# A change to a kernel

A Trainium2 kernel in raw Bass. Each change is traced through the code before it is run; then its result is given, and at the end why.

## The inputs

From the reference program:

~~~python
kernel_name = 'mk_adj_preln_d2_adj_r2_e0e623'
~~~

The reference program's inputs, by name, type and shape:

~~~text
x: float32 [3327, 256]
adj: float32 [3327, 3327]
L0_gnn_W_sa: float32 [256, 256]
L0_gnn_a_sa: float32 [1, 512]
L0_gnn_W_gcnb: float32 [256, 256]
L0_gnn_b_gcnb: float32 [256]
L0_gnn_Wa: float32 [1, 512]
L0_gnn_ba: float32 [1]
L0_gnn_Wb: float32 [1, 512]
L0_gnn_bb: float32 [1]
L1_gnn_weight: float32 [256, 256]
L1_gnn_bias: float32 [256]
L1_gnn_node_w: float32 [256, 1]
L1_gnn_edge_w: float32 [256, 256]
~~~

## The kernel

This version passes the check below. Parts that the changes do not touch are left out, as marked.

~~~python
from contextlib import ExitStack
import concourse.bass as bass
from concourse import mybir
from concourse.alu_op_type import AluOpType as ALU
ACT = mybir.ActivationFunctionType
F32, F16, BF16, U32, I32 = mybir.dt.float32, mybir.dt.float16, mybir.dt.bfloat16, mybir.dt.uint32, mybir.dt.int32
X, XY = mybir.AxisListType.X, mybir.AxisListType.XY
P = 128
BANK = 512
H_SCALE = 16.0
W_TOP = 64.0
OUT_SCALE = 1.0 / 16.0
UNSCALE = 1.0 / (H_SCALE * W_TOP * OUT_SCALE)
G_SCALE = 1024.0
MASKED = 1.0e30
# ... lines 16 to 24 left out
def build(nc, x, adj, W_sa, a_sa, W_gcnb, b_gcnb, Wa, ba, Wb, bb, weight, bias, node_w, edge_w, out):
    N, D = x.shape
    KC = D // P
    T = -(-N // P)
    NP = T * P
    TAIL = N - (T - 1) * P
    assert D == 256 and T % 2 == 0 and 0 < TAIL < P
    CHUNKS = [(c, min(BANK, NP - c)) for c in range(0, NP, BANK)]
    NCH = len(CHUNKS)
    CV = D + 2
    BPB = BANK // P
    GROUPS_T = [(g, min(2 * BPB, T - g)) for g in range(0, T, 2 * BPB)]
# ... lines 37 to 44 stand in the diff
    SB = 4
    assert PAIRS % 2 == 1 and PAIRS > 2 * SB
    with ExitStack() as ctx:
        def sb(name, shape, dt=F32):
            return ctx.enter_context(nc.sbuf_tensor(name, shape, dt))
        def sem(name):
            return ctx.enter_context(nc.semaphore(name))
        xres = sb("xres", [P, T, D])
        ident = sb("ident", [P, P])
# ... lines 54 to 65 left out
        rstd = sb("rstd", [P, T])
        tmp_t = sb("tmp_t", [P, T])
        tmp_n = sb("tmp_n", [P, T])
        shift = sb("shift", [P, T])
# ... lines 70 to 74 left out
        nodes = sb("nodes", [P, T])
# ... lines 76 to 89 left out
        hn = [slb[:, 0:RB * D].rearrange("p (b d) -> p b d", b=RB),
# ... lines 91 to 102 left out
        raw = [adjt[:, :, :].bitcast(F16).rearrange("p b n -> p (b n)"), wide[:, 0:2 * NP]]
        mask_all = [m.bitcast(BF16) for m in raw]
        masks = [m.rearrange("p (u m i) -> p m u i", u=2, i=P) for m in mask_all]
        scores = [m[:, :, :].rearrange("p b n -> p (b n)").rearrange("p (m u i) -> p m u i", u=2, i=P)
                  for m in (chain, adjr)]
        ehl16 = ehl[:, :, :].bitcast(F16)
        num = ehl16.rearrange("p b (q t i) -> p b q t i", q=2, i=P)
        rows_t = ehl16.rearrange("p q (k n) -> p q k n", k=KC)
        chain_t = chain[:, :, :].rearrange("p b (t i) -> p b t i", i=P)
        run_max = slb[:, 0:BANK]
# ... lines 113 to 115 left out
        smr = chain[0:6, 1, :]
        def col(n):
            return cvec[:, n:n + 1]
        srmin, nmx, nmx_all, gbias, zmax, zmax_all, zsum, zsum_all, zinv, l1scale, lnb, fac, lowest = map(col, range(13))
        adj_turned = nc.dram_tensor("adj_turned", [T, P, NP], F16, kind="Internal").ap()
        sl_row = nc.dram_tensor("sl_row", [1, NP], F32, kind="Internal").ap()
        tb = [ctx.enter_context(nc.psum_tensor(f"turn{k}", [P, BANK], F32)) for k in range(4)]
        acc_a = [ctx.enter_context(nc.psum_tensor(f"acc_a{b}", [P, BANK], F32)) for b in range(2)]
        acc_b = [ctx.enter_context(nc.psum_tensor(f"acc_b{b}", [P, BANK], F32)) for b in range(2)]
        sc_bank, mx_bank, bc_bank = tb, acc_a[0], acc_a[1]
        edge_bank = [[acc_a[0], acc_a[1]], [tb[2], tb[3]]]
        y_bank, v_bank = tb, acc_a + acc_b
        tb16 = [bank[:, :].bitcast(F16) for bank in tb]
        pad_zero = sem("pad_zero")
        x_loaded = [sem(f"x_loaded{n}") for n in range(len(X_PARTS))]
        cast_ok = sem("cast_ok")
        w_pow2 = sem("w_pow2")
        w_loaded, b_loaded = sem("w_loaded"), sem("b_loaded")
        adj_ready = [sem(f"adj_ready{b}") for b in range(2)]
        adj_pad = sem("adj_pad")
        ident_ok = sem("ident_ok")
        pool_sum = sem("pool_sum")
        u_ok = sem("u_ok")
# ... lines 139 to 145 stand in the diff
        rows_lo = sem("rows_lo")
        small_done = sem("small_done")
        nmx_ok = sem("nmx_ok")
        g_ok = sem("g_ok")
        cols_ok = sem("cols_ok")
        gcol_ok = sem("gcol_ok")
        small_mm, small_out = sem("small_mm"), sem("small_out")
        sl_stored = sem("sl_stored")
        slb_ok = sem("slb_ok")
# ... lines 155 to 177 left out
        supp_hi = sem("supp_hi")
        supp_lo = sem("supp_lo")
        z_ok = sem("z_ok")
# ... lines 181 to 184 left out
        adj_saved = [sem(f"adj_saved{b}") for b in range(2)]
        raw_loaded = [sem(f"raw_loaded{b}") for b in range(2)]
        mb_ok = sem("mb_ok")
        sc_mm = sem("sc_mm")
        scan_ok = sem("scan_ok")
        mx_ok = sem("mx_ok")
        mxt_mm = sem("mxt_mm")
        negm_ok = sem("negm_ok")
        bc_mm = sem("bc_mm")
# ... lines 194 to 200 stand in the diff
        o_ok = sem("o_ok")
        stored = sem("stored")
        vec_mark, pool_mark = sem("vec_mark"), sem("pool_mark")
        adj_rows = adj[:, :]
        def split_product(pe, psum, parts_l, parts_r, start=True, stop=True):
            n = len(parts_l[0])
            for i, (a, c) in enumerate((a, c) for k in range(n) for a, c in
                                       ((parts_l[0][k], parts_r[0][k]), (parts_l[0][k], parts_r[1][k]),
                                        (parts_l[1][k], parts_r[0][k]))):
# ... lines 210 to 213 left out
        def blocks(k):
            return range(k * BPB, min((k + 1) * BPB, T))
        block = ctx.enter_context(nc.Block())
        @block.sync
        def _(sp):
# ... lines 219 to 221 left out
            for n, (t, m) in enumerate(X_PARTS):
                m = min(m, T - 1 - t)
                sp.dma_start(xres[:, t:t + m, :],
                             x[t * P:(t + m) * P, :].rearrange("(t p) d -> p t d", p=P)).then_inc(x_loaded[n], 16)
            sp.wait_ge(pad_zero, 1)
            sp.dma_start(xres[0:TAIL, T - 1, :], x[body:N, :]).then_inc(x_loaded[-1], 16)
            sp.wait_ge(w_loaded, 16 * W_LOADS)
            def load(t, b, rows=P):
                sp.dma_start(adjr[0:rows, b, 0:N], adj_rows[bass.ds(t * P, rows), :]).then_inc(adj_ready[b], 16)
            def save(t, b):
                sp.wait_ge(turn_out, NG * (t + 1))
                sp.dma_start(adj_turned[bass.ds(t, 1), :, :].squeeze(),
# ... lines 234 to 238 left out
            sp.wait_ge(small_out, NCH)
            sp.dma_start(sl_row[:, :], smr[5:6, :]).then_inc(sl_stored, 16)
# ... lines 241 to 244 left out
            with sp.Fori(0, T - 7, 2) as t0:
                for b in range(2):
                    save(t0 + b, b)
                    sp.wait_ge(cast_ok, t0 + b + 3)
                    load(t0 + b + 4, b)
# ... lines 250 to 257 left out
            def load_raw(q, par):
                sp.dma_start(raw[par].rearrange("p (u n) -> p u n", u=2),
                             adj_turned[bass.ds(2 * q, 2), :, :].rearrange("u p n -> p u n")).then_inc(raw_loaded[par], 16)
# ... lines 261 to 265 left out
            sp.wait_ge(edge_mm, KC * NCH)
            load_raw(1, 1)
            with sp.Fori(2, PAIRS - 2, 2) as q0:
                for par in range(2):
                    sp.wait_ge(scan_ok, PAIRS * (q0 + par - 1))
                    load_raw(q0 + par, par)
            sp.wait_ge(scan_ok, PAIRS * (PAIRS - 2))
            load_raw(PAIRS - 1, 0)
        @block.gpsimd
        def _(pool):
# ... lines 276 to 283 left out
            nc.gpsimd.partition_all_reduce(amax_all[:, :], amax[:, :], P, bass.bass_isa.ReduceOp.max).then_inc(pool_sum, 1)
# ... lines 285 to 289 left out
            for n, (c, w) in enumerate(SPLITS):
                nc.gpsimd.tensor_scalar(whi[:, :, c:c + w], wall[:, :, c:c + w], 1.0, 0.0, ALU.mult, ALU.add).then_inc(w_hi, 1)
                pool.wait_ge(w_hi, n + 1)
                nc.gpsimd.tensor_tensor(wlo[:, :, c:c + w], wall[:, :, c:c + w], whi[:, :, c:c + w],
                                        ALU.subtract).then_inc(w_split, 1)
            def cast(t, b, first=False):
# ... lines 296 to 299 left out
                nc.gpsimd.tensor_scalar(adj16[:, :], adjr[:, b, :], 1.0, 0.0, ALU.mult, ALU.add).then_inc(cast_ok, 1)
# ... lines 301 to 303 left out
            nc.gpsimd.partition_all_reduce(nmx_all, nmx, P, bass.bass_isa.ReduceOp.max).then_inc(pool_sum, 1)
            def low(t, b, first):
                pool.wait_ge(num_hi, t + 1)
                if not first:
                    pool.wait_ge(v_done, t - 1)
                nc.gpsimd.tensor_tensor(num[:, b, 1], chain_t[:, b], num[:, b, 0], ALU.subtract).then_inc(num_lo, 1)
            cast(1, 1)
            low(0, 0, True)
            cast(2, 0)
            low(1, 1, True)
            cast(3, 1)
            with pool.Fori(2, T - 3, 2) as t0:
                for b in range(2):
                    low(t0 + b, b, False)
# ... lines 318 to 323 stand in the diff
            pool.wait_ge(zmax_in, 1)
            nc.gpsimd.partition_all_reduce(zmax_all, zmax, P, bass.bass_isa.ReduceOp.max).then_inc(pool_sum, 1)
            pool.wait_ge(zexp_ok, 1)
            nc.gpsimd.partition_all_reduce(zsum_all, zsum, P, bass.bass_isa.ReduceOp.add).then_inc(pool_sum, 1)
# ... lines 328 to 339 stand in the diff
                          allow_slow_non_contiguous=True).then_inc(w_loaded, 16)
            for q in range(2):
                for n, g in enumerate((Wa, Wb)):
                    act.dma_start(wall[:, :, SM + 2 * q + n:SM + 2 * q + n + 1],
                                  g[0:1, q * D:(q + 1) * D].rearrange("o (k p) -> p k o", p=P),
                                  allow_slow_non_contiguous=True).then_inc(w_loaded, 16)
                act.dma_start(arow[:, q, :], a_sa[0, q * D:(q + 1) * D].partition_broadcast(P)).then_inc(w_loaded, 16)
            act.dma_start(bg[:, :], b_gcnb.partition_broadcast(P)).then_inc(b_loaded, 16)
# ... lines 348 to 374 stand in the diff
                                     scale=OUT_SCALE).then_inc(y_hi_ok, 1)
            with act.Fori(0, T // RB * RB - RB + 1, RB) as t0:
                for b in range(RB):
                    y_high(t0 + b, b)
            for t in range(T // RB * RB, T):
                y_high(t, t % RB)
            act.wait_ge(g_ok, 1)
            nc.scalar.activation(gcol[:, :], sm[:, :, 4], ACT.Exp, bias=gbias, scale=-0.01).then_inc(gcol_ok, 1)
            nc.scalar.activation(eps_col[:, :], sm[:, :, 5], ACT.Exp, bias=gbias, scale=0.01).then_inc(gcol_ok, 1)
            act.wait_ge(gcol_ok, 3)
            def v_high(t, b):
                act.wait_ge(v_mm, t + 1)
                nc.scalar.activation(v_hi[:, bass.ds(t, 1), 0:D].squeeze(), v_bank[b][:, 0:D], ACT.Copy,
                                     scale=tmp_t[:, bass.ds(t, 1)]).then_inc(v_hi_ok, 1)
            def gate_tanh(t, b):
                act.wait_ge(gate_in, t + 1)
                nc.scalar.activation(tg[:, b, :], gates[:, b, :], ACT.Tanh, scale=0.5).then_inc(gate_out, 1)
            def mix_tanh(t, b):
                act.wait_ge(mix_in, t + 1)
                nc.scalar.activation(act_out[:, b, :], mix[:, b, :], ACT.Tanh, scale=0.5).then_inc(mix_out, 1)
            def expo(t, b):
                act.wait_ge(relu_ok, t + 1)
                nc.scalar.activation(chain[:, b, :], chain[:, b, :], ACT.Exp, scale=-0.99).then_inc(exp_ok, 1)
            def turned(t, b, g, early=False):
# ... lines 399 to 404 left out
                nc.scalar.activation(adj_t[:, b, m:m + n].rearrange("p t i -> p (t i)"), tb16[g][:, 0:n * P],
                                     ACT.Copy).then_inc(turn_out, 1)
            def numer_high(t, b, early=False):
# ... lines 408 to 410 left out
                nc.scalar.activation(num[:, b, 0], chain_t[:, b], ACT.Copy).then_inc(num_hi, 1)
# ... lines 412 to 415 left out
            def v_highs(start, end):
                with act.Fori(start, end - RB + 1, RB) as t0:
                    for b in range(RB):
                        v_high(t0 + b, b)
# ... lines 420 to 429 left out
            with act.Fori(2, T - 1, 2) as t0:
                for b in range(2):
                    t = t0 + b
                    gate_tanh(t - 2, b)
                    expo(t, b)
                    turned(t, b, 0)
                    turned(t, b, 1)
                    mix_tanh(t - 2, b)
                    turned(t, b, 2)
                    turned(t, b, 3)
# ... lines 440 to 470 stand in the diff
                    act.wait_ge(edge_mm, KC * k + m + 1)
                    nc.scalar.activation(eh_t[0][:, m, bass.ds(c, w)], edge_bank[par][m][:, 0:w], ACT.Copy,
                                         scale=OUT_SCALE).then_inc(edge_hi, 1)
            with act.Fori(0, NCH - 2, 2) as k0:
                for par in range(2):
                    edge_high(k0 + par, (k0 + par) * BANK, BANK, par)
            edge_high(NCH - 1, *CHUNKS[-1], 0)
            act.wait_ge(zneg_ok, 1)
            nc.scalar.activation(nodes[:, :], nodes[:, :], ACT.Exp, bias=zmax_all, accum_out=zsum).then_inc(zexp_ok, 1)
            def make_mask(q, par):
                act.wait_ge(raw_loaded[par], 8 * (q - par) + 16)
                nc.scalar.activation(mask_all[par], raw[par], ACT.Identity, bias=lowest, scale=MASKED).then_inc(mb_ok, 1)
            def numer(t, u, par, first=False):
# ... lines 484 to 486 left out
                nc.scalar.activation(num[:, u, 0], scores[par][:, :, u, :], ACT.Exp, bias=lnb,
                                     scale=l1scale).then_inc(p_hi, 1)
                act.wait_ge(p_hi, t + 1)
                nc.scalar.activation(scores[par][:, :, u, :], scores[par][:, :, u, :], ACT.Exp, bias=lnb,
                                     scale=l1scale).then_inc(expd, 1)
            def store(t):
                act.wait_ge(o_ok, t + 1)
                act.dma_start(out[bass.ds(t * P, P), :], xres[:, bass.ds(t, 1), :].squeeze()).then_inc(stored, 16)
            def pair(p, par, first=False, masks_left=True):
                numer(2 * p, 0, par, first)
                if masks_left:
                    make_mask(p + 2, par)
                if not first:
                    store(2 * p - 2)
# ... lines 501 to 508 stand in the diff
                    pair(p0 + n, 1 - n)
            pair(PAIRS - 2, 1, masks_left=False)
            pair(PAIRS - 1, 0, masks_left=False)
            store(T - 2)
            act.wait_ge(o_ok, T)
            act.dma_start(out[(T - 1) * P:N, :], xres[0:TAIL, T - 1, :]).then_inc(stored, 16)
            act.wait_ge(stored, 16 * T)
        @block.vector
        def _(vec):
# ... lines 518 to 526 left out
            v.memset(xres[96:P, T - 1, :], 0.0).then_inc(pad_zero, 1)
            step(v.memset(lnb, LN_EXP_SCALE))
            step(v.memset(lowest, -MASKED))
            step(v.memset(wall[:, :, WCOLS - 1:WCOLS], 0.0))
            def x_stats(n):
                t, m = X_PARTS[n]
                vec.wait_ge(x_loaded[n], 16 if n + 1 < len(X_PARTS) else 32)
                for b in range(m):
                    v.bn_stats(stats[:, t + b, :], xres[:, t + b, :]).then_inc(st_ok, 1)
# ... lines 536 to 538 left out
            for k in range(KC):
                for q, c in ((1, U_R), (0, U_L)):
                    v.tensor_tensor_reduce(out=scrap[:, q], in0=wall[:, k, SA:SA + D], in1=arow[:, q, :], scale=1.0,
                                           scalar=0.0, op0=ALU.mult, op1=ALU.add, accum_out=wall[:, k, c:c + 1]).then_inc(u_ok, 1)
# ... lines 543 to 548 left out
            def norm_steps(a, z):
                st = stats[:, a:z, :]
                me, te, va, rs, sh = (m[:, a:z] for m in (mean, tmp_n, var, rstd, shift))
                free(v.tensor_tensor(me, st[:, :, 1], st[:, :, 4], ALU.add))
                free(v.tensor_tensor(va, st[:, :, 2], st[:, :, 5], ALU.add))
                step(v.tensor_tensor(te, st[:, :, 1], st[:, :, 4], ALU.subtract))
                yield
                free(v.tensor_scalar(va, va, 1.0 / D, EPS_LN, ALU.mult, ALU.add))
                step(v.scalar_tensor_tensor(out=te, in0=te, scalar=0.25, in1=te, op0=ALU.mult, op1=ALU.mult))
                step(v.tensor_tensor(va, va, te, ALU.add))
                yield
                step(v.tensor_scalar(rs.bitcast(I32), va.bitcast(I32), -0.5, RSQRT_BITS, ALU.mult, ALU.add))
                for scale in (1.0, 1.0, H_SCALE):
                    step(v.scalar_tensor_tensor(out=te, in0=rs, scalar=-0.5 * scale, in1=rs, op0=ALU.mult, op1=ALU.mult))
                    yield
                    step(v.tensor_tensor(te, te, va, ALU.mult))
# ... lines 565 to 574 stand in the diff
                                       in0=tb[b][:, 0:D].rearrange("p (k n) -> p k n", k=KC), scalar=0.0,
                                       in1=rows_t[:, 0, :, bass.ds(t * P, P)], op0=ALU.max,
# ... lines 577 to 582 stand in the diff
            step(v.reciprocal(wscale[:, :], pow2[:, :]))
            step(v.tensor_scalar(wscale[:, :], wscale[:, :], W_TOP, None, ALU.mult))
            v.nop().then_inc(w_pow2, 1)
# ... lines 586 to 604 stand in the diff
            step(v.tensor_scalar(nmx, srmin, -1.0, None, ALU.mult))
            v.nop().then_inc(nmx_ok, 1)
            def y_low(t, b):
                vec.wait_ge(y_hi_ok, t + 1)
                v.scalar_tensor_tensor(out=y_lo[:, bass.ds(t, 1), 0:D].squeeze(), in0=y_bank[b][:, 0:D],
                                       scalar=OUT_SCALE, in1=y_hi[:, bass.ds(t, 1), 0:D].squeeze(),
                                       op0=ALU.mult, op1=ALU.subtract).then_inc(y_lo_ok, 1)
            with vec.Fori(0, T // RB * RB - RB + 1, RB) as t0:
                for b in range(RB):
                    y_low(t0 + b, b)
# ... lines 615 to 618 left out
            v.nop().then_inc(g_ok, 1)
# ... lines 620 to 622 left out
            step(v.tensor_tensor(y_lo[:, :, D:D + 2], sm[:, :, 0:2], y_hi[:, :, D:D + 2], ALU.subtract))
            v.nop().then_inc(cols_ok, 1)
            vec.wait_ge(gcol_ok, 2)
            step(v.tensor_scalar(tmp_t[:, :], gcol[:, :], OUT_SCALE, None, ALU.mult))
            v.nop().then_inc(gcol_ok, 1)
            def sums(t, b):
                v.tensor_tensor(chain_t[:, b], slb[:, bass.ds(t * P, P)].unsqueeze(1).broadcast_to([P, T, P]),
                                srt[:, :].unsqueeze(2).broadcast_to([P, T, P]), ALU.add).then_inc(sum_ok, 1)
# ... lines 631 to 633 left out
            def v_low(t, b):
                vec.wait_ge(v_hi_ok, t + 1)
                v.scalar_tensor_tensor(out=v_lo[:, bass.ds(t, 1), 0:D].squeeze(), in0=v_bank[b][:, 0:D],
                                       scalar=tmp_t[:, bass.ds(t, 1)], in1=v_hi[:, bass.ds(t, 1), 0:D].squeeze(),
                                       op0=ALU.mult, op1=ALU.subtract).then_inc(v_lo_ok, 1)
            def v_lows(start, end):
                with vec.Fori(start, end - RB + 1, RB) as t0:
                    for b in range(RB):
                        v_low(t0 + b, b)
# ... lines 643 to 652 left out
            def finish_a(t, b):
                vec.wait_ge(v_done, t + 1)
                v.scalar_tensor_tensor(out=gates[:, b, :], in0=acc_a[b][:, D:D + 2], scalar=unsc[:, G_SM:G_SM + 1],
                                       in1=rab[:, bass.ds(t, 1), :].squeeze(), op0=ALU.mult, op1=ALU.add).then_inc(gate_in, 1)
                v.tensor_scalar(den[:, b, 0:1], acc_b[b][:, D:D + 1], eps_col[:, bass.ds(t, 1)], None,
                                ALU.add).then_inc(fin, 1)
                v.scalar_tensor_tensor(out=mix[:, b, :], in0=acc_a[b][:, 0:D], scalar=unsc[:, G_GC:G_GC + 1],
                                       in1=bg[:, :], op0=ALU.mult, op1=ALU.add).then_inc(fin, 1)
                vec.wait_ge(fin, FIN * t + 1)
                v.reciprocal(den[:, b, 1:2], den[:, b, 0:1]).then_inc(fin, 1)
            def finish_b(t, b):
                vec.wait_ge(gate_out, t + 1)
                v.tensor_scalar(tg[:, b, :], tg[:, b, :], 0.5, 0.5, ALU.mult, ALU.add).then_inc(fin, 1)
                vec.wait_ge(fin, FIN * t + 4)
                v.tensor_scalar(den[:, b, 2:3], tg[:, b, 0:1], den[:, b, 1:2], fac, ALU.mult, ALU.mult).then_inc(fin, 1)
                v.tensor_scalar(mix[:, b, :], mix[:, b, :], tg[:, b, 1:2], None, ALU.mult).then_inc(fin, 1)
                vec.wait_ge(fin, FIN * t + 6)
                v.scalar_tensor_tensor(out=mix[:, b, :], in0=acc_b[b][:, 0:D], scalar=den[:, b, 2:3],
                                       in1=mix[:, b, :], op0=ALU.mult, op1=ALU.add).then_inc(mix_in, 1)
            def finish_c(t, b):
                vec.wait_ge(mix_out, t + 1)
                v.tensor_scalar(act_out[:, b, :], act_out[:, b, :], 0.5, 0.5, ALU.mult, ALU.add).then_inc(fin, 1)
                vec.wait_ge(fin, FIN * t + 7)
                xt = xres[:, bass.ds(t, 1), :].squeeze()
                v.tensor_tensor(xt, act_out[:, b, :], xt, ALU.add).then_inc(fin, 1)
                vec.wait_ge(fin, FIN * t + 8)
                v.bn_stats(stats[:, bass.ds(t, 1), :].squeeze(), xt).then_inc(fin, 1)
# ... lines 680 to 694 left out
            def columns():
                step(v.tensor_scalar(gcol[:, :], gcol[:, :], G_SCALE, None, ALU.mult))
                step(v.tensor_copy(v_hi[:, :, D], gcol[:, :]))
                step(v.tensor_tensor(v_lo[:, :, D], gcol[:, :], v_hi[:, :, D], ALU.subtract))
                v.nop().then_inc(cols_ok, 1)
            attend(0, 0, True)
            vec.wait_ge(b_loaded, 16 * 4)
            for n in range(2):
                step(v.tensor_scalar(rab[:, :, n], sm[:, :, 2 + n], bab[:, n:n + 1], None, ALU.add))
            step(v.tensor_scalar(eps_col[:, :], eps_col[:, :], EPS_ATT * G_SCALE, None, ALU.mult))
            step(v.tensor_scalar(fac, unsc[:, G_SA:G_SA + 1], G_SCALE, None, ALU.mult))
            attend(1, 1, True)
            with vec.Fori(2, T - 1, 2) as t0:
                for b in range(2):
# ... lines 709 to 717 stand in the diff
            finish_a(T - 1, 1)
# ... lines 719 to 729 stand in the diff
            def rows_and_support(start, end):
# ... lines 731 to 750 stand in the diff
                    vec.wait_ge(edge_hi, KC * k + m + 1)
                    v.scalar_tensor_tensor(out=eh_t[1][:, m, bass.ds(c, w)], in0=edge_bank[par][m][:, 0:w],
                                           scalar=OUT_SCALE, in1=eh_t[0][:, m, bass.ds(c, w)], op0=ALU.mult,
                                           op1=ALU.subtract).then_inc(edge_lo, 1)
            with vec.Fori(0, NCH - 2, 2) as k0:
                for par in range(2):
                    edge_low(k0 + par, (k0 + par) * BANK, BANK, par)
            edge_low(NCH - 1, *CHUNKS[-1], 0)
            vec.wait_ge(pool_sum, 3)
            step(v.tensor_reduce(zmax, nodes[:, :], X, ALU.max))
            v.nop().then_inc(zmax_in, 1)
            vec.wait_ge(pool_sum, 4)
            step(v.tensor_scalar(zmax_all, zmax_all, -1.0, None, ALU.mult))
            v.nop().then_inc(zneg_ok, 1)
            vec.wait_ge(pool_sum, 5)
            step(v.reciprocal(zinv, zsum_all))
            step(v.tensor_scalar(nodes[:, :], nodes[:, :], zinv, unsc[:, G_WT:G_WT + 1], ALU.mult, ALU.mult))
            F1 = 3
            def scan(p, par, c, first=False):
                if c == 0:
                    vec.wait_ge(mb_ok, p + 1)
                    if not first:
                        vec.wait_ge(p_lo, 2 * p - 2)
                vec.wait_ge(sc_mm, PAIRS * p + c + 1)
                v.tensor_tensor(scores[par][:, 2 * c:2 * c + 2],
                                sc_bank[c % SB][:, :].rearrange("p (m u i) -> p m u i", u=2, i=P),
                                masks[par][:, 2 * c:2 * c + 2], ALU.add).then_inc(scan_ok, 1)
# ... lines 778 to 781 left out
            def off(p, par, u):
                vec.wait_ge(bc_mm, p + 1)
                v.tensor_tensor(scores[par][:, :, u, :], scores[par][:, :, u, :],
                                bc_bank[:, u * P:(u + 1) * P].unsqueeze(1).broadcast_to([P, T, P]), ALU.add).then_inc(sub_ok, 1)
            def biggest(p, par, c, first=False):
                vec.wait_ge(scan_ok, PAIRS * p + c + 1)
                if c > 1:
                    vec.wait_ge(mx_ok, (PAIRS - 1) * p + c - 1)
                elif not first:
                    vec.wait_ge(mxt_mm, p)
                chunk = [scores[par][:, 2 * n:2 * n + 2].rearrange("p m u i -> p (m u i)") for n in (0, c)]
                v.tensor_tensor(run_max, chunk[0] if c == 1 else run_max, chunk[1], ALU.max).then_inc(mx_ok, 1)
            def keep(par, u):
                v.tensor_scalar(den[:, u, 3:4], negm[:, par, u:u + 1], 0.5 * MASKED, None, ALU.is_lt).then_inc(keep_ok, 1)
            def finish(t, b):
                vec.wait_ge(o_mm, t + 1)
                v.reciprocal(den[:, b, 0:1], acc_b[b][:, D:D + 1]).then_inc(fin1, 1)
                vec.wait_ge(fin1, F1 * t + 1)
                vec.wait_ge(keep_ok, t + 1)
                v.tensor_scalar(den[:, b, 1:2], den[:, b, 0:1], nodes[:, bass.ds(t, 1)], den[:, b, 3:4],
                                ALU.mult, ALU.mult).then_inc(fin1, 1)
                vec.wait_ge(fin1, F1 * t + 2)
                xt = xres[:, bass.ds(t, 1), :].squeeze()
                v.scalar_tensor_tensor(out=mix[:, b, :], in0=acc_b[b][:, 0:D], scalar=den[:, b, 1:2], in1=xt,
                                       op0=ALU.mult, op1=ALU.add).then_inc(fin1, 1)
                vec.wait_ge(fin1, F1 * t + 3)
                v.tensor_tensor(xt, mix[:, b, :], bw[:, :], ALU.add).then_inc(o_ok, 1)
            def pair(p, par, first=False, last=False):
                for c in range(PAIRS):
                    if not last:
# ... lines 812 to 828 left out
                if not last:
                    biggest(p + 1, 1 - par, PAIRS - 1)
            for c in range(PAIRS):
                scan(0, 0, c, True)
                if c > 0:
                    biggest(0, 0, c, True)
            pair(0, 0, first=True)
            with vec.Fori(1, PAIRS - 3, 2) as p0:
                for n in range(2):
# ... lines 838 to 843 stand in the diff
        def _(pe):
            pe.wait_ge(ident_ok, 3)
            def lhs(t):
                return [[rows_t[:, q, k, bass.ds(t * P, P)] for k in range(KC)] for q in range(2)]
            def wcols(c, w):
                return [[m[:, k, c:c + w] for k in range(KC)] for m in (whi, wlo)]
            def row_turn(layer, t, b, first=False):
                pe.wait_ge(hn_done, T * layer + t + 1)
                if not first:
                    pe.wait_ge(rows_lo, T * layer + t - RB + 1)
                for k in range(KC):
                    tr = nc.tensor.transpose(tb[b][:, k * P:(k + 1) * P], hn[layer][:, b, k * P:(k + 1) * P], ident[:, :])
                tr.then_inc(hn_turned, 1)
            def small_rows(k, c, w, first=False):
                pe.wait_ge(rows_lo, k * BPB + min(BPB, w // P))
                if not first:
                    pe.wait_ge(small_out, k)
                split_product(pe, acc_a[0][0:6, 0:w], wcols(SM, 6),
                              [[rows_t[:, q, j, bass.ds(c, w)] for j in range(KC)] for q in range(2)]).then_inc(small_mm, 1)
            for t in range(BPB):
                row_turn(0, t, t % RB, t < RB)
            for n in range(BPB):
                row_turn(0, BPB + n, n % RB)
            pe.wait_ge(w_split, 1)
            small_rows(0, *CHUNKS[0], True)
            with pe.Fori(2, NCH - 1) as k:
                for n in range(BPB):
                    row_turn(0, k * BPB + n, n % RB)
                small_rows(k - 1, (k - 1) * BANK, BANK)
            for t in range((NCH - 1) * BPB, T):
                row_turn(0, t, t % RB)
            small_rows(NCH - 2, *CHUNKS[-2])
            small_rows(NCH - 1, *CHUNKS[-1])
# ... lines 877 to 880 left out
            def project_rest(banks, c, done, read):
                with pe.Fori(RB, T // RB * RB - RB + 1, RB) as t0:
                    for b in range(RB):
                        project(t0 + b, banks[b], c, done, read)
# ... lines 885 to 889 left out
            pe.wait_ge(small_out, NCH)
            for t in range(T):
                tr = nc.tensor.transpose(acc_b[0][:, t * 8:t * 8 + 6], smr[:, t * P:(t + 1) * P], ident[0:6, 0:6])
# ... lines 893 to 904 left out
            def gather(t, b, g):
                pe.wait_ge(turn_out, NG * t + g + 1)
                m0, n = GROUPS_T[g]
                for m in range(m0, m0 + n):
                    for q, y in enumerate((y_hi, y_lo)):
                        mm = nc.tensor.matmul(acc_a[b][:, 0:CV], adj_t[:, b, m], y[:, m, :],
# ... lines 911 to 913 left out
            def attend(t, b, last=False):
                pe.wait_ge(num_hi, t + 1)
                for m in range(T):
                    for q, y in enumerate((v_hi, v_lo)):
                        nc.tensor.matmul(acc_b[b][:, 0:D + 1], num[:, b, 0, m], y[:, m, 0:D + 1],
                                         start=(m == 0 and q == 0), stop=False)
                if last:
# ... lines 921 to 923 left out
                for m in range(T):
                    mm = nc.tensor.matmul(acc_b[b][:, 0:D + 1], num[:, b, 1, m], v_hi[:, m, 0:D + 1],
                                          start=False, stop=(m == T - 1))
                mm.then_inc(v_done, 1)
            def tile0(t, b, last=False):
                pe.wait_ge(mix_in, t - 1)
                for g in range(NG):
                    if not last:
                        turn(t + 1, g)
                    gather(t, b, g)
                attend(t, b, last)
# ... lines 935 to 950 left out
            for g in range(NG):
                turn(2, g)
            attend(1, 1)
            with pe.Fori(2, T - 3, 2) as t0:
                for b in range(2):
                    tile0(t0 + b, b)
            tile0(T - 2, 0)
            tile0(T - 1, 1, last=True)
            def support(t, b, first=False):
# ... lines 960 to 965 stand in the diff
            pe.wait_ge(w_split, len(SPLITS))
            pe.wait_ge(mix_in, T)
            for t in range(RB):
                support(t, t % 2, t < 2)
            with pe.Fori(2 * RB, T // RB * RB - RB + 1, RB) as t0:
                for b in range(RB):
                    row_turn(1, t0 + b, b)
                    support(t0 + b - RB, b % 2)
# ... lines 974 to 977 left out
            def edge(k, c, w, par, first=False):
                for m in range(KC):
                    if not first:
                        pe.wait_ge(edge_lo, KC * (k - 2) + m + 1)
                    split_product(pe, edge_bank[par][m][:, 0:w], wcols(ED + m * P, P),
                                  [[rows_t[:, q, j, bass.ds(c, w)] for j in range(KC)] for q in range(2)]).then_inc(edge_mm, 1)
            edge(0, 0, BANK, 0, first=True)
            edge(1, BANK, BANK, 1, first=True)
            with pe.Fori(2, NCH - 2, 2) as k0:
                for par in range(2):
                    edge(k0 + par, (k0 + par) * BANK, BANK, par)
# ... lines 989 to 994 stand in the diff
                    pe.wait_ge(scan_ok, PAIRS * p + c - SB + 1 if c >= SB else PAIRS * p - PAIRS + max(range(c, PAIRS, SB)) + 1)
                for n in range(2):
                    m = 2 * c + n
                    mm = split_product(pe, sc_bank[c % SB][:, n * 2 * P:(n + 1) * 2 * P],
                                       [[eh_t[q][:, j, m * P:(m + 1) * P] for j in range(KC)] for q in range(2)],
                                       [[eh_t[q][:, j, bass.ds(p * 2 * P, 2 * P)] for j in range(KC)] for q in range(2)])
                mm.then_inc(sc_mm, 1)
            def turn_max(p, first=False):
                pe.wait_ge(mx_ok, (PAIRS - 1) * (p + 1))
# ... lines 1004 to 1008 left out
                                                 run_max[:, (2 * n + u) * P:(2 * n + u + 1) * P], ident[:, :])
                tr.then_inc(mxt_mm, 1)
            def spread_max(p, par, first=False):
                pe.wait_ge(negm_ok, p + 1)
                if not first:
                    pe.wait_ge(sub_ok, 2 * p)
                for u in range(2):
                    tr = nc.tensor.transpose(bc_bank[:, u * P:(u + 1) * P],
# ... lines 1017 to 1023 stand in the diff
                        pe.wait_ge(p_hi, t + 1)
# ... lines 1025 to 1031 stand in the diff
                if end == 3 * T:
                    mm.then_inc(o_mm, 1)
            def pair(p, par, first=False, second=False, last=False):
                for c in range(PAIRS):
                    if not last:
                        score(p + 1, c)
                    a, z = 12 * c, 12 * (c + 1)
                    if a < 3 * T and not first:
                        rows_out(p - 1, 1, a, min(z, 3 * T), second)
                    if c == 0:
# ... lines 1042 to 1048 stand in the diff
                score(0, c, True)
            pair(0, 0, first=True)
            pair(1, 1, second=True)
            with pe.Fori(2, PAIRS - 2, 2) as p0:
# ... lines 1053 to 1059 stand in the diff
    import numpy as _np
    import concourse.bacc as _bacc
    from concourse import mybir as _mybir
    from concourse.bass_utils import run_bass_kernel_spmd as _run
    nc = _bacc.Bacc("TRN2", target_bir_lowering=False, num_devices=1)
    arrays, args = {}, []
    for name in _INS:
        a = _np.ascontiguousarray(inputs[name])
        arrays[f"in_{name}"] = a
# ... lines 1069 to 1073 left out
~~~

## The check

Each version is built for the chip and then run in the instruction-level simulator with its race detector on. The run must end, and the outputs must be finite and agree with the reference within bounds. A version can fail by a data race, a semaphore race, a deadlock, NaN or inf, wrong values, a read of memory that it has not written, or a refusal by the build. The simulator fills memory that was never written with NaN and refuses most reads of bytes that still belong to an earlier tile.

## Change 1, to the kernel above

~~~diff
--- before.py
+++ after.py
@@ -37,8 +37,9 @@
     NG = len(GROUPS_T)
     X_PARTS = [(0, 6), (6, 6), (12, 6), (18, T - 18)]
     W_LOADS = 11
+    RB = 4
+    LOOPED = (T - RB) // RB * RB
     SUP = 4
-    RB = 4
     assert NG == 4
     assert NCH == 7
     PAIRS = T // 2
@@ -139,7 +140,7 @@
         w_amax = sem("w_amax")
         w_scaled, w_hi, w_split = sem("w_scaled"), sem("w_hi"), sem("w_split")
         dve = sem("dve")
-        norm_ok = sem("norm_ok")
+        fac_ok = sem("fac_ok")
         hn_done = sem("hn_done")
         hn_turned = sem("hn_turned")
         rows_hi = sem("rows_hi")
@@ -194,7 +195,7 @@
         sub_ok = sem("sub_ok")
         expd = sem("expd")
         p_hi = sem("p_hi")
-        p_lo = sem("p_lo")
+        p_lo, p_lo_last = sem("p_lo"), sem("p_lo_last")
         o_mm = sem("o_mm")
         fin1 = sem("fin1")
         keep_ok = sem("keep_ok")
@@ -318,6 +319,10 @@
                     cast(t0 + b + 2, b)
             low(T - 2, 0, False)
             low(T - 1, 1, False)
+            def make_mask(par):
+                pool.wait_ge(raw_loaded[par], 16)
+                nc.gpsimd.tensor_scalar(mask_all[par], raw[par], MASKED, -MASKED, ALU.mult, ALU.add).then_inc(mb_ok, 1)
+            make_mask(0)
             pool.wait_ge(z_ok, T)
             nc.gpsimd.affine_select(out=nodes[:, T - 1:T], in_=nodes[:, T - 1:T], compare_op=ALU.is_gt,
                                     fill=-MASKED, base=TAIL, pattern=[[0, 1]], channel_multiplier=-1).then_inc(pool_sum, 1)
@@ -328,12 +333,16 @@
             def low(t, u, par):
                 pool.wait_ge(expd, t + 1)
                 nc.gpsimd.tensor_tensor(num[:, u, 1], scores[par][:, :, u, :], num[:, u, 0], ALU.subtract).then_inc(p_lo, 1)
+            make_mask(1)
             for u in range(2):
                 low(u, u, 0)
-            with pool.Fori(1, PAIRS - 1, 2) as p0:
+            with pool.Fori(1, PAIRS - 3, 2) as p0:
                 for n in range(2):
                     for u in range(2):
                         low(2 * (p0 + n) + u, u, 1 - n)
+            low(T - 4, 0, 1)
+            low(T - 3, 1, 1)
+            low(T - 2, 0, 0)
         @block.scalar
         def _(act):
             act.dma_start(wall[:, :, ND:ND + 1], node_w.rearrange("(k p) c -> p k c", p=P),
@@ -348,27 +357,26 @@
             act.dma_start(bw[:, :], bias.partition_broadcast(P)).then_inc(b_loaded, 16)
             act.dma_start(bab[:, 0:1], ba.partition_broadcast(P)).then_inc(b_loaded, 16)
             act.dma_start(bab[:, 1:2], bb.partition_broadcast(P)).then_inc(b_loaded, 16)
-            def norm(layer, t, b, first=False):
-                if not first:
-                    act.wait_ge(hn_turned, T * layer + t - RB + 1)
-                nc.scalar.activation(hn[layer][:, b, :], xres[:, bass.ds(t, 1), :].squeeze(), ACT.Identity,
-                                     bias=shift[:, bass.ds(t, 1)], scale=rstd[:, bass.ds(t, 1)]).then_inc(hn_done, 1)
             def high(layer, t, b):
                 act.wait_ge(hn_turned, T * layer + t + 1)
                 nc.scalar.activation(rows_t[:, 0, :, bass.ds(t * P, P)],
                                      tb[b][:, 0:D].rearrange("p (k n) -> p k n", k=KC), ACT.Relu).then_inc(rows_hi, 1)
-            act.wait_ge(norm_ok, 1)
-            for t in range(RB):
-                norm(0, t, t, True)
-            LOOPED = (T - RB) // RB * RB
-            with act.Fori(0, LOOPED - RB + 1, RB) as t0:
-                for b in range(RB):
-                    high(0, t0 + b, b)
-                    norm(0, t0 + b + RB, b)
-            for t in range(LOOPED, T):
+            def small_row(k, c, w):
+                act.wait_ge(small_mm, k + 1)
+                nc.scalar.activation(smr[:, bass.ds(c, w)], acc_a[0][0:6, 0:w], ACT.Copy, scale=fac[0:6]).then_inc(small_out, 1)
+            for t in range(BPB):
                 high(0, t, t % RB)
-                if t + RB < T:
-                    norm(0, t + RB, t % RB)
+            for t in range(BPB, 2 * BPB):
+                high(0, t, t % RB)
+            act.wait_ge(fac_ok, 1)
+            with act.Fori(2, NCH - 1) as k:
+                for n in range(BPB):
+                    high(0, k * BPB + n, n % RB)
+                small_row(k - 2, (k - 2) * BANK, BANK)
+            for t in range((NCH - 1) * BPB, T):
+                high(0, t, t % RB)
+            for k in range(NCH - 3, NCH):
+                small_row(k, *CHUNKS[k])
             def y_high(t, b):
                 act.wait_ge(y_mm, t + 1)
                 nc.scalar.activation(y_hi[:, bass.ds(t, 1), 0:D].squeeze(), y_bank[b][:, 0:D], ACT.Copy,
@@ -440,31 +448,24 @@
                     numer_high(t, b)
             gate_tanh(T - 2, 0)
             mix_tanh(T - 2, 0)
-            act.wait_ge(norm_ok, 2)
-            for t in range(RB):
-                norm(1, t, t, True)
             act.wait_ge(v_done, T - 1)
             for t in range(RB):
                 high(1, t, t)
-            for t in range(RB, 2 * RB):
-                norm(1, t, t % RB)
             gate_tanh(T - 1, 1)
             mix_tanh(T - 1, 1)
             def support_high(t, b):
                 act.wait_ge(supp_mm, t + 1)
                 nc.scalar.activation(s_hi[:, bass.ds(t, 1), 0:D].squeeze(), acc_b[b][:, 0:D], ACT.Copy,
                                      scale=OUT_SCALE).then_inc(supp_hi, 1)
-            with act.Fori(RB, LOOPED - RB + 1, RB) as t0:
+                nc.scalar.activation(nodes[:, bass.ds(t, 1)], acc_b[b][:, D:D + 1], ACT.Copy, scale=fac).then_inc(z_ok, 1)
+            act.wait_ge(fac_ok, 2)
+            with act.Fori(RB, T // RB * RB - RB + 1, RB) as t0:
                 for b in range(RB):
                     high(1, t0 + b, b)
-                    norm(1, t0 + b + RB, b)
                     support_high(t0 + b - SUP, (b - SUP) % 2)
-            act.wait_ge(norm_ok, 3)
-            for t in range(LOOPED, T + SUP):
+            for t in range(T // RB * RB, T + SUP):
                 if t < T:
                     high(1, t, t % RB)
-                if t + RB < T:
-                    norm(1, t + RB, t % RB)
                 support_high(t - SUP, (t - SUP) % 2)
             def edge_high(k, c, w, par):
                 for m in range(KC):
@@ -501,8 +502,6 @@
                 numer(2 * p + 1, 1, par, first)
                 if not first:
                     store(2 * p - 1)
-            make_mask(0, 0)
-            make_mask(1, 1)
             pair(0, 0, first=True)
             with act.Fori(1, PAIRS - 3, 2) as p0:
                 for n in range(2):
@@ -565,10 +564,14 @@
                     step(v.scalar_tensor_tensor(out=rs, in0=te, scalar=1.5 * scale, in1=rs, op0=ALU.add, op1=ALU.mult))
                     yield
                 step(v.scalar_tensor_tensor(out=sh, in0=me, scalar=-0.5, in1=rs, op0=ALU.mult, op1=ALU.mult))
-                v.nop().then_inc(norm_ok, 1)
             def norm_stats(a, z):
                 for _ in norm_steps(a, z):
                     pass
+            def norm(layer, t, b, first=False):
+                if not first:
+                    vec.wait_ge(hn_turned, T * layer + t - RB + 1)
+                v.tensor_scalar(hn[layer][:, b, :], xres[:, bass.ds(t, 1), :].squeeze(), rstd[:, bass.ds(t, 1)],
+                                shift[:, bass.ds(t, 1)], ALU.mult, ALU.add).then_inc(hn_done, 1)
             def rows_low(layer, t, b):
                 vec.wait_ge(rows_hi, T * layer + t + 1)
                 v.scalar_tensor_tensor(out=rows_t[:, 1, :, bass.ds(t * P, P)],
@@ -577,6 +580,8 @@
                                        op1=ALU.subtract).then_inc(rows_lo, 1)
             vec.wait_ge(st_ok, T)
             norm_stats(0, T)
+            for t in range(RB):
+                norm(0, t, t, True)
             vec.wait_ge(pool_sum, 1)
             step(v.tensor_scalar(amax_all[:, :], amax_all[:, :], 1e-30, None, ALU.max))
             step(v.tensor_scalar(pow2[:, :].bitcast(U32), amax_all[:, :].bitcast(U32), 0x7F800000, None, ALU.bitwise_and))
@@ -586,19 +591,15 @@
             step(v.tensor_scalar(unsc[:, :], pow2[:, :], UNSCALE, None, ALU.mult))
             step(v.tensor_tensor(l1scale, unsc[:, G_ED:G_ED + 1], unsc[:, G_ED:G_ED + 1], ALU.mult))
             step(v.tensor_scalar(fac, unsc[:, G_SM:G_SM + 1], OUT_SCALE, None, ALU.mult))
-            def small_row(k, c, w):
-                vec.wait_ge(small_mm, k + 1)
-                v.tensor_scalar(smr[:, bass.ds(c, w)], acc_a[0][0:6, 0:w], fac[0:6], None, ALU.mult).then_inc(small_out, 1)
-            for t in range(BPB):
+            v.nop().then_inc(fac_ok, 1)
+            with vec.Fori(0, LOOPED - RB + 1, RB) as t0:
+                for b in range(RB):
+                    rows_low(0, t0 + b, b)
+                    norm(0, t0 + b + RB, b)
+            for t in range(LOOPED, T):
                 rows_low(0, t, t % RB)
-            with vec.Fori(1, NCH - 1) as k:
-                for n in range(BPB):
-                    rows_low(0, k * BPB + n, n % RB)
-                small_row(k - 1, (k - 1) * BANK, BANK)
-            for t in range((NCH - 1) * BPB, T):
-                rows_low(0, t, t % RB)
-            small_row(NCH - 2, *CHUNKS[-2])
-            small_row(NCH - 1, *CHUNKS[-1])
+                if t + RB < T:
+                    norm(0, t + RB, t % RB)
             vec.wait_ge(small_done, 1)
             step(v.tensor_copy(sm[:, :, :], acc_b[0][:, 0:8 * T].rearrange("p (t c) -> p t c", c=8)[:, :, 0:6]))
             step(v.tensor_reduce(srmin, sm[:, :, 4], X, ALU.min))
@@ -709,9 +710,13 @@
                     attend(t0 + b, b)
             vec.wait_ge(fin, FIN * (T - 2))
             norm_stats(0, T - 2)
+            for t in range(RB):
+                norm(1, t, t, True)
             finish_a(T - 2, 0)
             finish_b(T - 2, 0)
             finish_c(T - 2, 0)
+            for t in range(RB, 2 * RB):
+                norm(1, t, t % RB)
             vec.wait_ge(v_done, T)
             for t in range(RB):
                 rows_low(1, t, t)
@@ -719,11 +724,11 @@
             finish_b(T - 1, 1)
             finish_c(T - 1, 1)
             step(v.tensor_scalar(fac, unsc[:, G_ND:G_ND + 1], OUT_SCALE, None, ALU.mult))
+            v.nop().then_inc(fac_ok, 1)
             v.memset(s_hi[:, :, D:CV], 1.0).then_inc(ones_ok, 1)
             v.memset(s_lo[:, :, D:CV], 0.0).then_inc(ones_ok, 1)
             def support_low(t, b):
                 vec.wait_ge(supp_hi, t + 1)
-                v.tensor_scalar(nodes[:, bass.ds(t, 1)], acc_b[b][:, D:D + 1], fac, None, ALU.mult).then_inc(z_ok, 1)
                 v.scalar_tensor_tensor(out=s_lo[:, bass.ds(t, 1), 0:D].squeeze(), in0=acc_b[b][:, 0:D],
                                        scalar=OUT_SCALE, in1=s_hi[:, bass.ds(t, 1), 0:D].squeeze(),
                                        op0=ALU.mult, op1=ALU.subtract).then_inc(supp_lo, 1)
@@ -731,20 +736,24 @@
                 with vec.Fori(start, end - RB + 1, RB) as t0:
                     for b in range(RB):
                         rows_low(1, t0 + b, b)
+                        norm(1, t0 + b + RB, b)
                         support_low(t0 + b - SUP, (b - SUP) % 2)
             rows_and_support(RB, 2 * RB)
             vec.wait_ge(fin, FIN * T)
             steps = norm_steps(T - 2, T)
             for t in range(2 * RB, 4 * RB):
                 rows_low(1, t, t % RB)
+                norm(1, t + RB, t % RB)
                 next(steps, None)
                 support_low(t - SUP, (t - SUP) % 2)
             for _ in steps:
                 pass
-            rows_and_support(4 * RB, T // RB * RB)
-            for t in range(T // RB * RB, T + SUP):
+            rows_and_support(4 * RB, LOOPED)
+            for t in range(LOOPED, T + SUP):
                 if t < T:
                     rows_low(1, t, t % RB)
+                if t + RB < T:
+                    norm(1, t + RB, t % RB)
                 support_low(t - SUP, (t - SUP) % 2)
             def edge_low(k, c, w, par):
                 for m in range(KC):
@@ -838,6 +847,8 @@
                     pair(p0 + n, 1 - n)
             pair(PAIRS - 2, 1)
             pair(PAIRS - 1, 0, last=True)
+            vec.wait_ge(expd, T)
+            v.tensor_tensor(num[:, 1, 1], scores[0][:, :, 1, :], num[:, 1, 0], ALU.subtract).then_inc(p_lo_last, 1)
             finish(T - 2, 0)
             finish(T - 1, 1)
         @block.tensor
@@ -960,6 +971,7 @@
                 pe.wait_ge(rows_lo, T + t + 1)
                 if not first:
                     pe.wait_ge(supp_lo, t - 1)
+                    pe.wait_ge(z_ok, t - 1)
                 split_product(pe, acc_b[b][:, 0:D + 1], lhs(t), wcols(WT, D + 1)).then_inc(supp_mm, 1)
             for t in range(RB, 2 * RB):
                 row_turn(1, t, t % RB)
@@ -989,6 +1001,7 @@
             edge(NCH - 1, *CHUNKS[-1], 0)
             pe.wait_ge(edge_lo, KC * NCH)
             pe.wait_ge(supp_lo, T)
+            pe.wait_ge(z_ok, T)
             pe.wait_ge(ones_ok, 2)
             def score(p, c, first=False):
                 if c >= SB or not first:
@@ -1017,7 +1030,7 @@
                                              negm[:, par, u:u + 1].broadcast_to([P, P]), ident[:, :])
                 tr.then_inc(bc_mm, 1)
             ROW_STEPS = [(0, s, m) for m in range(T) for s in (s_hi, s_lo)] + [(1, s_hi, m) for m in range(T)]
-            def rows_out(pair_no, u, start, end, first=False):
+            def rows_out(pair_no, u, start, end, first=False, final=False):
                 t = 2 * pair_no + u
                 for n in range(start, end):
                     if n == 0:
@@ -1025,7 +1038,10 @@
                         if not first:
                             pe.wait_ge(fin1, F1 * (t - 1))
                     if n == 2 * T:
-                        pe.wait_ge(p_lo, t + 1)
+                        if final:
+                            pe.wait_ge(p_lo_last, 1)
+                        else:
+                            pe.wait_ge(p_lo, t + 1)
                     a, s, m = ROW_STEPS[n]
                     mm = nc.tensor.matmul(acc_b[u][:, 0:D + 1], num[:, u, a, m], s[:, m, 0:D + 1],
                                           start=(n == 0), stop=(n == 3 * T - 1))
@@ -1042,7 +1058,7 @@
                         turn_max(p, first)
                     if c == 1:
                         spread_max(p, par, first)
-                    if z > 3 * T:
+                    if z > 3 * T and not last:
                         rows_out(p, 0, max(a - 3 * T, 0), z - 3 * T, first)
             F1 = 3
             for c in range(PAIRS):
@@ -1053,7 +1069,10 @@
                 for n in range(2):
                     pair(p0 + n, n)
             pair(PAIRS - 1, 0, last=True)
-            rows_out(PAIRS - 1, 1, 0, 3 * T)
+            rows_out(PAIRS - 1, 0, 0, 2 * T)
+            rows_out(PAIRS - 1, 1, 0, 2 * T)
+            rows_out(PAIRS - 1, 0, 2 * T, 3 * T)
+            rows_out(PAIRS - 1, 1, 2 * T, 3 * T, final=True)
 _INS = ['x', 'adj', 'L0_gnn_W_sa', 'L0_gnn_a_sa', 'L0_gnn_W_gcnb', 'L0_gnn_b_gcnb', 'L0_gnn_Wa', 'L0_gnn_ba',
         'L0_gnn_Wb', 'L0_gnn_bb', 'L1_gnn_weight', 'L1_gnn_bias', 'L1_gnn_node_w', 'L1_gnn_edge_w']
 def kernel(**inputs):
~~~

### Trace

**Step 1. The diff, hunk by hunk.**
- Constants: `RB` and `LOOPED` move up.
- Semaphores: `norm_ok` goes; `fac_ok` and `p_lo_last` come.
- Pool: `make_mask(0)` before the `z_ok` wait and `make_mask(1)` after the zsum reduce, touching `raw`, `mask_all` and `mb_ok`. The `low` loop is shorter, with three peeled calls.
- ScalarE: loses `norm`. Gains `small_row` (`acc_a[0]`, `smr`, `fac`) and the `nodes` column (`acc_b[b]`, `z_ok`). Its first two masks go.
- VectorE: gains `norm` for both layers and `fac_ok`, loses `small_row` and the `nodes` write, gains the last low part (`num[:, 1, 1]`).
- TensorE: `z_ok` waits, a `final` flag, and a new order of the last `rows_out`.

**Step 2. Sizes.** NCH == 7, with T even and PAIRS odd, gives T = 26, PAIRS = 13, NP = 3328. Chunks are six of 512 and one of 256. BPB = RB = 4, LOOPED = 20, T//RB*RB = 24.

**Step 3. Layer 0 rows: can the engines wait on each other?** VectorE runs `norm(0, 0..3)`, then the scale steps, then `fac_ok` = 1, then `rows_low(t)`, `norm(t+4)`. ScalarE runs `high` 0..7 and waits `fac_ok` 1. TensorE's `row_turn(4)` needs rows_lo 1, which comes after the scale steps. Those need `pool_sum` 1, which no printed row work feeds.
The VectorE loop takes t0 = 0..16, covering norms 4..23; the tail t = 20, 21 adds norms 24, 25. `norm(t)` waits hn_turned t-3, so the read of slot b is over before it is overwritten. All 26 rows are normalised.

**Step 4. `small_row` on ScalarE.** TensorE issues small_rows(0) before row_turn(8). In trip k = 2 it turns 8..11, and small_rows(1) waits small_out 1. ScalarE in trip k = 2 does high 8..11, then small_row(0). Trip k = 5 ends with small_row(3). The tail does high 24, 25 and small rows 4, 5, 6, while TensorE turns 24, 25 and waits small_out 5, then 6. It drains.
`fac[0:6]` is a [6,1] scale on a Copy, the form `v_high` uses. VectorE next rewrites `fac` after `small_done`, behind small_out NCH, so the reads are over.

**Step 5. Is `rstd`/`shift` ready without `norm_ok`?** The last write is `step(...sh...)`, and the old nop signalled readiness straight after such steps. The body of `step` is left out. For columns 24, 25, eight `next` calls meet eight yields, and `for _ in steps: pass` runs the shift step. `norm(1, 24)` comes at t = 20, later.

**Step 6. Layer 1 start.** VectorE writes `norm(1, 0..3)` after fin FIN*24. TensorE turns layer-1 rows in `attend(..., last)`, whose body is left out. VectorE `norm(1, 4..7)` waits hn_turned 27..30. Those turns follow num_hi 26, which rests on VectorE work already issued. ScalarE gives gate and mix tanh 24 before its v_done wait, so `finish_b/c(24)` completes.
ScalarE `high(1, 0..3)` precedes tanh 25, and VectorE `rows_low(1, 0..3)` precedes `finish_a(25)`: no cycle.
The bytes of `hn[1]` are in omitted lines. VectorE writes them without ordering against ScalarE's last `numer_high`, so an alias there stays an unverified risk.

**Step 7. Support loop.** VectorE: rows_low(4), norm(8) waiting hn_turned 31, support_low(0) waiting supp_hi 1. ScalarE: fac_ok 2, high(4), support_high(0). TensorE has turned 4..7 and issued support(0), and support(2) waits supp_lo 1 and z_ok 1. Middle: t = 12 normalises row 16. Last: VectorE 20..29, ScalarE loop 4..23 then 24..29. Counts reach 26. `fac` is rewritten after finish 25 and signalled, so the value is right.

**Step 8. Who reads `acc_b[b]` together?** ScalarE's first activation ends in `.then_inc(supp_hi, 1)`, then a second reads `acc_b[b][:, D:D + 1]` and increments z_ok. VectorE waits only supp_hi t+1 and reads `acc_b[b][:, 0:D]`. Nothing orders these two reads. The Trainium skill's PSUM page counts a ScalarE read beside a VectorE read of one bank and quadrant as a collision on the chip. Both are reads, so no value changes hands and a detector of conflicting writes sees nothing. A detector that models bank occupancy would stop here. TensorE's overwrite is held by both supp_lo and z_ok. This remains open as a real hazard.

**Step 9. `mb_ok` has two incrementers.** Can ScalarE's mask 2 stand in for Pool's mask 1? Scan 0 needs mb_ok 1, which Pool alone can give. ScalarE's `make_mask(2, 0)` comes after `numer(0, 0)`. TensorE's turn_max and spread_max place `off(0)` beside chunks 0 and 1 of the next scan, and scan 1 starts with mb_ok 2. If the omitted VectorE lines put that scan first, mask 2 follows the wait for 2. They are unseen, but `for c` opens with `if not last:`.
Mask arithmetic: 1 gives 1e30 - 1e30 = 0 and 0 gives -1e30, as before. load_raw(2, 0) waits scan_ok 13, after mask 0 was used.

**Step 10. Does Pool block?** `make_mask(0)` waits raw_loaded[0] 16 and `make_mask(1)` waits raw_loaded[1] 16, whose load needs edge_mm 14. The edge stage waits for no later Pool step: VectorE's pool_sum waits for 3, 4 and 5 come after its edge_low loop. load_raw(0, 0) is in omitted lines.

**Step 11. Pool low counts.** Pair 0 gives 2. `Fori(1, 10, 2)` takes 1, 3, 5, 7, 9, which is pairs 1..10. Then t = 22, 23 (par 1) and 24 (par 0): 25 increments. VectorE's largest wait is 2*12 - 2 = 22. VectorE handles t = 25 with expd 26 and scores[0], u = 1. ScalarE's p_hi wait precedes the expd increment, so num[:, 1, 0] has landed.

**Step 12. TensorE end.** The last pair issues rows_out(11, 1) through 78 and skips pair 12. Then t = 24 steps 0..51 need fin1 69, and t = 25 steps 0..51 need fin1 72. Both finishes belong to VectorE's last pair, before its expd wait. The two groups are open at once in different banks, so `start` clears neither's bits. Then p_lo 25 with o_mm 25, p_lo_last 1 with o_mm 26, and finish 24, 25 follow.

**Step 13. Weighing.** Counts, loop bounds and hand-offs agree wherever printed. The riskiest new access is the `nodes` activation beside `support_low` on one PSUM bank. Its overwrite is closed by `pe.wait_ge(z_ok, t - 1)`, but the read-with-read overlap is closed by no line and would be a bank conflict if the check counts reads. The hidden `hn[1]` bytes come second. The likelier forecast is a pass, with a data race as the main alternative.

Verdict before the run: it passes the check (chance of passing: 62 in 100).

### Result

The version failed with a data race.

~~~text
PsumBankConflict: PSUM bank conflict (core 0): DVE READ(acc_b0) and the earlier Activation READ(acc_b0) both use PSUM bank 6, partitions 0-31, and nothing orders them: the earlier instruction is Activation instruction #313 and engine DVE is only synchronized with Activation instructions through #312.
Prior Instruction I-730 : ACT Activation out=[dt.float32@nodes_set:R[Activation_tmp_728][[26, 128], [1, 1]]] in=[dt.float32@acc_b0_set+256:[[512, 128], [1, 1]], 0, dt.float32@cvec_set+11:[[13, 128], [1, 1]], 0] func=ActivationFunctionType.Copy  update:S[z_ok]++1
Current Instruction I-1989 : DVE TensorScalarPtr wait:S[supp_hi]>=1 out=[dt.float16@yv_set+6708:[[26832, 128], [1, 256]]] in=[dt.float32@acc_b0_set:[[512, 128], [1, 256]], 0.0625, dt.float16@yv_set:[[26832, 128], [1, 256]]] op0=AluOpType.mult reverse0=False op1=AluOpType.subtract reverse1=False apply_transpose=False is_tensor_scalar_addr=False is_scalar_tensor_tensor=True is_tensor_tensor_scan=False negate_second_output=False  update:S[supp_lo]++1
~~~

## Trying a fix

Step 8 found this: I-730 is the `nodes` read of `acc_b0` that updates `z_ok`, Activation #313. I-1989, in `support_low`, waits only `supp_hi` >= 1, which covers #312. VectorE needs `z_ok` t + 1 too, which covers every trip and the tail.

~~~diff
--- before.py
+++ after.py
@@ -730,4 +730,5 @@
             def support_low(t, b):
                 vec.wait_ge(supp_hi, t + 1)
+                vec.wait_ge(z_ok, t + 1)
                 v.scalar_tensor_tensor(out=s_lo[:, bass.ds(t, 1), 0:D].squeeze(), in0=acc_b[b][:, 0:D],
                                        scalar=OUT_SCALE, in1=s_hi[:, bass.ds(t, 1), 0:D].squeeze(),
~~~

Each `support_high` increments `z_ok` once, so count t + 1 puts both ScalarE reads of tile t before the VectorE read. ScalarE needs only `fac_ok` 2 and `supp_mm`, both given without this `support_low`, so no cycle arises. The layer 1 norms before I-1989 raised no complaint, which weakens the `hn[1]` risk. Still untested are the two incrementers of `mb_ok` and the reordered end of the last pair; their printed counts agree, so a pass is likelier. Chance of passing: 80 in 100.

The patched version passed the check.

The run confirms that both waits together order the two reads; the patched version was not run on a chip. It cures the fault, giving up only the overlap of the `nodes` read with `support_low`. TensorE's `z_ok` waits become redundant. "ScalarE needs only `fac_ok` 2 and `supp_mm`" is false: `high(1, t0 + b, b)` ahead also waits `hn_turned`, which the earlier norms and turns feed, so no cycle forms.

## Why change 1 failed

The Trainium skill's PSUM page decides: a ScalarE read and a VectorE read of one bank and quadrant collide, even at disjoint columns. Before the change VectorE made the `nodes` read itself, in its own queue. A chip would be harmed if the reads overlap, which `supp_hi` allows by releasing VectorE just as the `nodes` read comes up: the page measures error 1004 and mostly wrong data for colliding readers.

The trace in hindsight. Step 8 found the exact pair and said that nothing orders the reads. It left the pair open as a real hazard, yet played it down for the check: "Both are reads, so no value changes hands and a detector of conflicting writes sees nothing". By the page it cites, colliding readers mostly get wrong data, so the absence of a write is no excuse, and the check does report such a pair. Step 13 repeated the doubt, "if the check counts reads", and forecast a pass over an access it had shown to be closed by no line.

The recounted numbers hold: T = 26, eight `yield`s against eight `next` calls, 25 Pool lows, a largest `p_lo` wait of 22 on VectorE, and `fin1` 69 and 72.

The other worries, the bytes of `hn[1]` in step 6 and the two incrementers of `mb_ok` in step 9, stand unchanged in the patched version, and its run reported neither. For `mb_ok`, mask 2 is safe if it is ordered after the wait for 2, which rests on left-out VectorE lines, or after the two Pool masks that the wait counts, which no printed line shows. The pass does not settle either worry for a chip.

To carry over. When a PSUM access moves to another engine, check that it is ordered, one way or the other, against every access of another engine to that bank and quadrant, reads included. Where a semaphore gives that order, the wait must cover the last access that has to come first, not only an earlier one on the same engine.
